# A change to a kernel

A Trainium2 kernel in raw Bass. Each change is traced through the code before it is run; then its result is given, and at the end why.

## The inputs

From the reference program:

~~~python
kernel_name = 'mk_macaron_d1_jaxref_r8_7b8864'
_drawn_inputs = setup_inputs
def setup_inputs(seed: int=0):
    np.random.seed(seed)
    _w = jnp.asarray
    def _L0_attn_setup():
        import jax, jax.numpy as jnp
        import numpy as np
        B, S, E, H, G = (2, 256, 256, 16, 4)
        D = E // H
        key = jax.random.key(seed)
        ks = jax.random.split(key, 7)
        scale = 1.0 / np.sqrt(E)
        x = jax.random.normal(ks[0], (B, S, E), dtype=jnp.float32)
        Wq = jax.random.normal(ks[1], (H, E, D), dtype=jnp.float32) * scale
        bq = jax.random.normal(ks[2], (H, D), dtype=jnp.float32) * 0.02
        Wk = jax.random.normal(ks[3], (G, E, D), dtype=jnp.float32) * scale
        bk = jax.random.normal(ks[4], (G, D), dtype=jnp.float32) * 0.02
        Wv = jax.random.normal(ks[5], (G, E, D), dtype=jnp.float32) * scale
        bv = jax.random.normal(ks[6], (G, D), dtype=jnp.float32) * 0.02
        return {'x': x, 'Wq': Wq, 'bq': bq, 'Wk': Wk, 'bk': bk, 'Wv': Wv, 'bv': bv}
    _L0_attn_in = _L0_attn_setup()
    def _L0_ffn_setup():
        import jax, jax.numpy as jnp
        import numpy as np
        H, I, E = (256, 512, 8)
        B, S = (2, 256)
        key = jax.random.key(seed)
        ks = jax.random.split(key, 5)
        scale = 0.02
        return {'hidden_states': jax.random.normal(ks[0], (B, S, H), dtype=jnp.float32), 'router_w': jax.random.normal(ks[1], (H, E), dtype=jnp.float32) * scale, 'gate_w': jax.random.normal(ks[2], (E, H, I), dtype=jnp.float32) * scale, 'up_w': jax.random.normal(ks[3], (E, H, I), dtype=jnp.float32) * scale, 'down_w': jax.random.normal(ks[4], (E, I, H), dtype=jnp.float32) * scale}
    _L0_ffn_in = _L0_ffn_setup()
    _d = {'L0_attn_x': _L0_attn_in['x'], 'L0_attn_Wq': _L0_attn_in['Wq'], 'L0_attn_bq': _L0_attn_in['bq'], 'L0_attn_Wk': _L0_attn_in['Wk'], 'L0_attn_bk': _L0_attn_in['bk'], 'L0_attn_Wv': _L0_attn_in['Wv'], 'L0_attn_bv': _L0_attn_in['bv'], 'L0_ffn_router_w': _L0_ffn_in['router_w'], 'L0_ffn_gate_w': _L0_ffn_in['gate_w'], 'L0_ffn_up_w': _L0_ffn_in['up_w'], 'L0_ffn_down_w': _L0_ffn_in['down_w']}
    _x0 = _d['L0_attn_x']
    _d['L0_attn_x'] = jax.random.normal(jax.random.fold_in(jax.random.key(seed), 1), (8, 256, 256), dtype=_x0.dtype)
    del _x0
    return _d
def setup_inputs(seed=0):
    import zlib
    import numpy as np
    out = dict(_drawn_inputs(seed))
    spreads = {}
    factors = {'L0_attn_bq': 8.0,
     'L0_attn_bk': 8.0,
     'L0_ffn_router_w': 4.376,
     'L0_ffn_gate_w': 4.08,
     'L0_ffn_up_w': 4.045,
     'L0_ffn_down_w': 4.043}
    for name, (base, spread) in spreads.items():
        noise = np.random.default_rng([zlib.crc32(name.encode()), seed]).standard_normal(out[name].shape)
        drawn = base * np.exp(spread * noise) if base else spread * noise
        out[name] = jnp.asarray(drawn.astype(out[name].dtype))
    for name, factor in factors.items():
        out[name] = (out[name] * factor).astype(out[name].dtype)
    return out
~~~

## The kernel

This version passes the check below. Parts that the changes do not touch are left out, as marked.

~~~python
from contextlib import ExitStack
import concourse.bass as bass
import numpy as np
from concourse import mybir
F32 = mybir.dt.float32
BF16 = mybir.dt.bfloat16
I32 = mybir.dt.int32
ALU = mybir.AluOpType
ACT = mybir.ActivationFunctionType
AX = mybir.AxisListType
P = 128
B, S, H = 8, 256, 256
T = B * S
NT = T // P
C = H // P
TB = S // P
NE, I = 8, 512
IC = I // P
BA = 5
TA = TB * BA
NO = 14
SUB = 32
NQ = P // SUB
NP = 2 * NE + 1
MIX = 15
NSB = NE + NO
NS = 2 * NE + NO
WE = 3 * C * I
NH, NG, D = 16, 4, 16
HG = NH // NG
PAD = 2 * T
EPS = 1e-5
RSQRT_MAGIC = float(0x5F3759DF)
NEG = -1e30
Q_PART = (0, 0, 0, 2, 1, 1)
K_PART = (2, 1, 0, 0, 0, 1)
KROWS = len(Q_PART) * D
EARLY = 3
WARM = 10
WARM_ARM = 8
WARM_REST = 6
DOUBLE = 5
FIRST_HALF = 2 * NG
AHEAD = NG + 3
SCORES = 3 * NG + 3
WARM_FRONT = 7
WARM_WAIT = 12
WARM_RANKS = 3
# ... lines 49 to 54 stand in the diff
SLOTS = 4
LOGIT_BANK = (3, 0, 0)
LOGIT_ROUNDS = ((0, 4), (4, 5), (5, 8))
SIDE = (0, 2)
SLOT_STEP = (5, 6)
FINAL = B - 1
NQV = 4
QW = 64
NQB = S // QW
LATE = NH // 4 * B - 8
PAIRS = NG // 2
LATE_PAIR = PAIRS * B - 3
EARLY_ROWS = 2
CONST = {"ident": P, "desc": NE, "lower": NE * NE, "srow": NSB, "base": NE, "end": NE, "over": NE, "prow": 1, "pick": 2 * P // 4}
CONST_AT = dict(zip(CONST, np.cumsum([0] + list(CONST.values())[:-1]).tolist()))
CONST_N = sum(CONST.values())
CONSTB = {"identb": P, "before": P, "ones": P, "iota": P, "toks": NT * 2, "mask": 2 * P}
CONSTB_AT = dict(zip(CONSTB, np.cumsum([0] + list(CONSTB.values())[:-1]).tolist()))
CONSTB_N = sum(CONSTB.values())
def split_partitions(a, n):
    (row, p), *cols = a.ap
    return bass.AP(a.tensor, a.offset, [[row * (p // n), n], [row, p // n], [1, int(np.prod([c for _, c in cols]))]])
def chunk(n):
    if n < FIRST_HALF:
        return divmod(n, 2)
    if n < 3 * NG:
        return n - FIRST_HALF, 2
    return divmod(n, 3)
def chunks(n, u):
    at = 3 * (n + AHEAD) + u
    return range(at, at + 1) if at < 3 * NG * B else ()
def tile_of(p):
    return p if p < MIX or p >= NP else 2 * NE if p == MIX else p - 1
def mixed(p):
    return p == MIX or p >= NP
def mixed_before(p):
    return (p > MIX) + max(p - NP, 0)
def constants():
    p = np.arange(P)
    f = np.zeros((P, CONST_N), np.float32)
    b = np.zeros((P, CONSTB_N), np.float32)
    def put(a, at, name, v):
        v = np.asarray(v, np.float32).reshape(-1, np.asarray(v).shape[-1])
        a[:, at[name]:at[name] + v.shape[1]] = v
    put(f, CONST_AT, "ident", np.eye(P))
    put(f, CONST_AT, "desc", NE - np.arange(NE)[None])
    put(f, CONST_AT, "lower", (np.arange(NE)[None, :] < np.arange(NE)[:, None]).reshape(1, -1))
    put(f, CONST_AT, "srow", np.arange(NSB)[None])
    put(f, CONST_AT, "base", P * np.arange(NE)[None])
    put(f, CONST_AT, "end", P * (np.arange(NE)[None] + 1))
    put(f, CONST_AT, "over", P * (NE - 1 - np.arange(NE)[None]))
    put(f, CONST_AT, "prow", p[:, None])
    col = np.arange(2 * P // 4)
    put(f, CONST_AT, "pick", (p[:, None] % P // 32 % TB == col[None] // NE % TB) &
        (p[:, None] % 32 // NE == col[None] // (TB * NE)) & (p[:, None] % NE == col[None] % NE))
    toks = np.zeros((P, NT, 2))
    toks[:, :, 0] = P * np.arange(NT)[None] - PAD
    toks[:, :, 1] = p[:, None]
    put(b, CONSTB_AT, "toks", toks.reshape(P, -1))
    put(b, CONSTB_AT, "identb", np.eye(P))
    put(b, CONSTB_AT, "before", p[:, None] < p[None, :])
    put(b, CONSTB_AT, "ones", np.ones((1, P)))
    put(b, CONSTB_AT, "iota", p[None, :])
    half = np.arange(QW)
    put(b, CONSTB_AT, "mask", np.tile(np.where(half[None, :] > half[:, None], NEG, 0.0), (P // QW, 2 * P // QW)))
    return f, b
def macaron(nc, x, wq, bq, wkv, bk, bv, router, wall, constf, constb, onerow,
            out):
    with ExitStack() as ctx:
        def sb(name, shape, dt=F32):
            return ctx.enter_context(nc.sbuf_tensor(name, shape, dt))
        def sem(name):
            return ctx.enter_context(nc.semaphore(name))
        def dram(name, shape, dt=F32):
            return nc.dram_tensor(name, shape, dt).ap()
        rows = dram("rows", (T, H))
        x2d = dram("x2d", (T, H))
        ffn_out = [x2d, out]
        W = sb("W", [P, NE * WE])
        xnrT = sb("xnrT", [P, C, S])
        wr = sb("wr", [P, C, NE])
        wrc = sb("wrc", [P, C, NE])
        wq_s = sb("wq_s", [P, C, NH * D])
        wkv_s = sb("wkv_s", [P, C, 2 * NG * D])
        bq_s = sb("bq_s", [P, 2])
        bk_s = sb("bk_s", [NG * D, 1])
        bv_s = sb("bv_s", [P, NG * D])
        cf = sb("cf", [P, CONST_N])
        cb = sb("cb", [P, CONSTB_N], BF16)
        bn = sb("bn", [P, NT, 6])
        mv = sb("mv", [P, NT, 2])
        ve = sb("ve", [P, NT])
        rs = sb("rs", [P, NT], I32)
        nw = sb("nw", [P, NT])
        lg = sb("lg", [P, NT, NE])
        sg = sb("sg", [P, NT, NE])
        pay = sb("pay", [P, NT, 3])
        eq = sb("eq", [P, NT, NE])
        pm = sb("pm", [P, NT])
        oh = sb("oh", [P, NT, NE], BF16)
        pr = sb("pr", [P, NT, 3])
        vals = sb("vals", [P, NT, NV], BF16)
        rk = sb("rk", [P, NT, NE])
        rg = sb("rg", [P, NT, NE])
        pa = sb("pa", [P, TA], BF16)
        pos = sb("pos", [P, NT])
        gone = sb("gone", [P, TA])
        na = sb("na", [P, 2, NE])
        rem = sb("rem", [P, 2, NE])
        no = sb("no", [P, NE], I32)
        lw = sb("lw", [P, NE, NE])
        bt = sb("bt", [P, 9, NE])
        tl = sb("tl", [P, NE], I32)
        eq4 = sb("eq4", [P, NQ, NE])
        ef4 = sb("ef4", [P, 2, NQ])
        widx = sb("widx", [P, NQ], I32)
        eg = sb("eg", [1, NO - 1, NE])
        ef = sb("ef", [1, 2, NO - 1])
        eoff = sb("eoff", [1, NO], I32)
        ip = sb("ip", [P, 3, NT], I32)
        jt = sb("jt", [P, NT])
        rb = sb("rb", [P, NT], BF16)
        J = sb("J", [P, NT, NSB], BF16)
        R1 = sb("R1", [P, NT, P], BF16)
        JV = sb("JV", [P, 2 * 3 * S], BF16)
        V1 = JV[:, 0:TA * NV * NE].rearrange("p (t k e) -> p t k e", t=TA, k=NV)
        sl = sb("sl", [P, NV, NSB])
        tf = sb("tf", [P, NSB])
        sidx = sb("sidx", [P, NS], I32)
# ... lines 184 to 190 stand in the diff
        views, at_ = {}, full
        for name, d in shapes:
            n = int(np.prod(d))
            names = "abc"[:len(d)]
            views[name] = area[:, at_:at_ + n].rearrange(f"p ({' '.join(names)}) -> p {' '.join(names)}",
                                                         **dict(zip(names, d)))
            at_ += n
        xt, q32, qr, xn, xnT, PT = (views[name] for name in ("xt", "q32", "qr", "xn", "xnT", "PT"))
        PTf = PT.rearrange("p a b -> p (a b)")
        qp = views["qp"].rearrange("p a b c -> p (a b c)").bitcast(BF16).rearrange(
            "p (r k i m q) -> p r k i m q", r=2, k=3, i=NQB, m=2)
        stage = area[:, half:half + NQ * WE].rearrange("p (q n) -> p q n", q=NQ)
        avg = area[:, 0:P]
        zeros = PTf[:, 4 * I:5 * I]
        def part(at, *shape):
            n = int(np.prod(shape))
            names = "abc"[:len(shape)]
            v = area[:, at:at + n]
            if len(shape) > 1:
                v = v.rearrange(f"p ({' '.join(names)}) -> p {' '.join(names)}",
                                **dict(zip(names, shape)))
            return v, at + n
        xg, used = part(0, XG, H)
        xT, used = part(used, 2, C, P)
        xs, used = part(used, 2, H)
        sil, used = part(used, 2, I)
        hT, used = part(used, 2, IC, P)
        ob, used = part(used, OB, H)
        kv32 = sb("kv32", [P, S])
        k32, vT = kv32[0:NG * D], kv32
# ... lines 221 to 227 stand in the diff
        mT = sb("mT", [NH // 2 * NQB, P], BF16)
# ... lines 229 to 235 stand in the diff
        rc = sb("rc", [P, TB, 2 * HG])
        at = sb("at", [P, TB, 2 * HG * D])
        bank = [ctx.enter_context(nc.psum_tensor(f"bank{i}", [P, 512], F32)) for i in range(8)]
        bankm = bank[6][:, 0:P].bitcast(BF16)
        def cst(name):
            return cf[:, CONST_AT[name]:CONST_AT[name] + CONST[name]]
        def cstb(name):
            return cb[:, CONSTB_AT[name]:CONSTB_AT[name] + CONSTB[name]]
        ident, identb = cst("ident"), cstb("identb")
        rsf = rs[:].bitcast(F32)
        s_x = [sem(f"s_x{b}") for b in range(B)]
        s_cf = sem("s_cf")
        s_wr = sem("s_wr")
        s_cb = sem("s_cb")
        s_zero = sem("s_zero")
        s_lt = sem("s_lt")
        s_lc = sem("s_lc")
        s_wc = sem("s_wc")
        s_aw = sem("s_aw")
        s_w = [sem(f"s_w{e}") for e in range(NE)]
        s_const = sem("s_const")
        s_one = sem("s_one")
        dve = sem("dve")
        pool = sem("pool")
        s_st = [sem(f"s_st{k}") for k in range(3)]
        s_rs = [sem(f"s_rs{k}") for k in range(3)]
        s_xn = sem("s_xn")
        s_xp = [sem(f"s_xp{k}") for k in range(3)]
        s_xs = [sem(f"s_xs{k}") for k in range(3)]
        s_rowa = sem("s_rowa")
        s_rowb = sem("s_rowb")
        s_ls = sem("s_ls")
        s_sg = [sem(f"s_sg{l}") for l in range(2)]
        s_pace = sem("s_pace")
        s_lp = [sem(f"s_lp{l}") for l in range(2)]
        s_ex = [sem(f"s_ex{l}") for l in range(2)]
        s_oh = [sem(f"s_oh{l}") for l in range(2)]
        s_ra = [sem(f"s_ra{l}") for l in range(2)]
        s_ja = [sem(f"s_ja{l}") for l in range(2)]
        s_sa = [sem(f"s_sa{l}") for l in range(2)]
        s_ia = [sem(f"s_ia{l}") for l in range(2)]
        s_nb = [sem(f"s_nb{l}") for l in range(2)]
        s_jj = [sem(f"s_jj{l}") for l in range(2)]
        s_jb = [sem(f"s_jb{l}") for l in range(2)]
        s_sb = [sem(f"s_sb{l}") for l in range(2)]
        s_ib = [sem(f"s_ib{l}") for l in range(2)]
        s_us = [sem(f"s_us{l}") for l in range(2)]
        f_g = [[sem(f"f_g{l}_{i}") for i in range(XG)] for l in range(2)]
        f_xl = [sem(f"f_xl{l}") for l in range(2)]
        f_s = [[sem(f"f_s{l}_{i}") for i in range(OB)] for l in range(2)]
        f_xp = [sem(f"f_xp{l}") for l in range(2)]
        f_xs = [sem(f"f_xs{l}") for l in range(2)]
        f_gp = [sem(f"f_gp{l}") for l in range(2)]
        f_up = [sem(f"f_up{l}") for l in range(2)]
        f_si = [sem(f"f_si{l}") for l in range(2)]
        f_h = [sem(f"f_h{l}") for l in range(2)]
# ... lines 292 to 307 left out
        a_qs = [sem(f"a_qs{i}") for i in range(QB)]
# ... lines 309 to 313 left out
        a_mq = [sem(f"a_mq{i}") for i in range(QB)]
# ... lines 315 to 318 left out
        a_os = sem("a_os")
        a_ot = sem("a_ot")
# ... lines 321 to 387 left out
        def ln_newton(k, i, seen, eng=nc.gpsimd):
            t0, t1 = tiles(k, i)
            v, r, n = ve[:, t0:t1], rsf[:, t0:t1], nw[:, t0:t1]
            eng.wait_ge(s_st[k], i + 1)
            if eng is nc.gpsimd:
# ... lines 393 to 423 left out
        def round_guess(b, eng, count, seen):
            eng.wait_ge(s_st[2], aggregated(b))
            v = of_round(ve[:], b)
            eng.tensor_scalar(v, of_round(mv[:, :, 1], b), EPS, None, ALU.add).then_inc(count, 1)
            seen[0] += 1
            eng.wait_ge(count, seen[0])
            eng.tensor_scalar(of_round(rs[:], b), of_round(ve[:].bitcast(I32), b), -0.5, RSQRT_MAGIC,
                              ALU.mult, ALU.add).then_inc(count, 1)
            seen[0] += 1
            eng.wait_ge(count, seen[0])
# ... lines 434 to 444 left out
        def ln_apply(b, eng=nc.vector, which=range(TB)):
            done, n = (s_rs[1], 1 + (b >= 1) + (b >= 2)) if b < 5 else (s_rs[2], b - 4)
            eng.wait_ge(done, n)
            if b >= 2:
                eng.wait_ge(s_xp[1], b - 1)
                eng.wait_ge(s_xn, TB * b)
            for i in which:
                t = TB * b + i
                eng.tensor_scalar(xn[:, b % 2, i, :], xt[:, t, :], mv[:, t, 0:1], rsf[:, t:t + 1],
                                  ALU.subtract, ALU.mult).then_inc(s_xn, 1)
        def ln_transpose(k, b, ps):
# ... lines 456 to 463 left out
            for i in range(TB):
                for c in range(C):
                    last = nc.tensor.transpose(o[:, c, i * P:(i + 1) * P],
                                               src[:, i, c * P:(c + 1) * P], ident)
            last.then_inc(s_xp[k], 1)
        def ln_evacuate(k, b, ps):
            nc.scalar.wait_ge(s_xp[k], b + 1)
            dst = xnT[:, b % 2] if k < 2 else xnrT[:]
            nc.scalar.copy(dst, ps[:].rearrange("p (c s) -> p c s", c=C)).then_inc(s_xs[k], 1)
# ... lines 473 to 511 left out
        def logits_turn(i):
# ... lines 513 to 516 left out
            a.copy(turned[:, i % 2, 0:P], bank[LOGIT_BANK[i]][:, 0:P]).then_inc(s_lc, 1)
# ... lines 518 to 541 left out
        def logits_tiles_copy(b, ps):
            a = nc.scalar
            a.wait_ge(s_lt, B + b + 1)
            a.copy(xnrT[:, 0, 0:P], ps[:, 0:P]).then_inc(s_lc, 1)
        def logits_tiles_pick(b, ps):
            pe = nc.tensor
            pe.wait_ge(s_lc, len(LOGIT_ROUNDS) + b + 1)
            pe.matmul(ps[:, S:S + TB * NE], xnrT[:, 0, 0:P], cst("pick")[:, 0:TB * NE],
                      start=True, stop=True).then_inc(s_lp[1], 1)
        def logits_copy(b, ps):
            a = nc.scalar
            a.wait_ge(s_lp[1], b + 1)
            a.copy(lg[:, TB * b:TB * b + TB], ps[:, 0:TB * NE].rearrange("p (t e) -> p t e", e=NE)).then_inc(s_ls, 1)
# ... lines 555 to 572 left out
        def rows_written(eng, phase):
            if phase == 0:
                eng.wait_ge(s_rowa, 16 * BA)
            else:
                eng.wait_ge(s_rowb, 16 * (B - BA))
        def write_rows(eng, b):
            eng.wait_ge(a_x3, PAIRS * (b + 1))
            eng.dma_start(rows[S * b:S * b + S, :].rearrange("(t p) f -> p t f", p=P),
# ... lines 581 to 642 left out
        def rest_places(l, seen, ranks):
# ... lines 644 to 660 left out
            mark(v.tensor_scalar(bt[:, 4, :], bt[:, 0, :], float(NQ), None, ALU.min), seen)
            link(v.tensor_scalar(bt[:, 5, :], bt[:, 1, :], float(NQ), None, ALU.min), seen)
# ... lines 663 to 714 left out
        def rest_experts(l, seen):
            v = nc.vector
            link(v.tensor_tensor(eq4[:], bt[:, 1, :].unsqueeze(1).to_broadcast([P, NQ, NE]),
                                 cst("srow")[:, 0:NQ].unsqueeze(2).to_broadcast([P, NQ, NE]), ALU.is_le), seen)
# ... lines 719 to 725 left out
            link(v.tensor_scalar(ef[:, 1, :], ef[:, 0, :], float(NE - 1), float(WE), ALU.min, ALU.mult), seen)
# ... lines 727 to 731 left out
        def first_ranks_pe(l, ranks, counts):
# ... lines 733 to 738 left out
            for s in range(1, TA):
                last = pe.matmul(ranks[:, s * NE:n], cstb("ones"), o2[:, 0:n - s * NE],
                                 start=False, stop=(s == TA - 1))
            last.then_inc(s_ra[l], 1)
        def first_counts_pe(ps):
            for t in range(TA):
                nc.tensor.matmul(ps[:, NV * NE:NV * NE + NE], cstb("ones"), oh[:, t, :],
# ... lines 746 to 756 left out
        def rest_ranks_pe(l, ranks):
# ... lines 758 to 762 left out
            for s in range(1, NT - TA):
                pe.matmul(ranks[:, TA * NE + s * NE:P], cstb("ones"), o2[:, 0:n - s * NE],
                          start=False, stop=(s == NT - TA - 1))
            for t in range(TA, NT):
                last = pe.matmul(ranks[:, P + NE:P + 2 * NE], cstb("ones"), oh[:, t, :],
# ... lines 768 to 777 left out
        def tiles_over(eng, l):
            eng.wait_ge(s_us[l], 3)
            return eng.value_load(eoff[0:1, NO - 1:NO], min_val=0, max_val=NO - 1)
# ... lines 781 to 793 left out
        def load_group(q):
            nc.gpsimd.indirect_dma_start(
                stage[:, q, :], None, wall, bass.IndirectOffsetOnAxis(ap=widx[:, q:q + 1], axis=0)).then_inc(s_sw, 16)
# ... lines 797 to 839 left out
        def zero_rows(p):
# ... lines 841 to 843 left out
            p.dma_start(x2d[0:S, :].rearrange("(t p) f -> p t f", p=P),
                        zeros.rearrange("p (t f) -> p t f", t=TB)).then_inc(s_plain, 16)
        def ffn_pool(l, seen):
# ... lines 847 to 853 left out
            for j in range(1, NP - 1 if l == 0 else NP):
# ... lines 855 to 870 left out
                if STAGE <= j < STAGE + NQ:
# ... lines 872 to 880 left out
        def weights_at(k):
            return nc.tensor.value_load(eoff[0:1, bass.ds(k, 1)], min_val=0, max_val=(NE - 1) * WE)
        def tile_bank(l, n):
            return bank[1 if l == 1 and n == 0 else 5]
        def ffn_transpose(l, n):
# ... lines 886 to 889 left out
            for c in range(C):
                last = pe.transpose(tile_bank(l, n)[:, c * P:(c + 1) * P],
                                    xs[:, n % 2, c * P:(c + 1) * P], ident)
            last.then_inc(f_xp[l], 1)
        def ffn_transpose_hidden(l, n):
# ... lines 895 to 899 left out
            for i in range(IC):
                last = pe.transpose(bank[4][:, i * P:(i + 1) * P], hh[:, n % 2, i * P:(i + 1) * P], ident)
            last.then_inc(f_hp[l], 1)
        def ffn_gate_up(l, j, off):
# ... lines 904 to 908 left out
            for m, done in ((0, f_gp), (1, f_up)):
                ps = bank[2 * m + j % 2]
                for c in range(C):
                    w = (m * C + c) * I
                    if j == MIX:
                        for q in range(NQ):
                            last = pe.matmul(ps[SUB * q:SUB * q + SUB, :], xT[:, j % 2, c, SUB * q:SUB * q + SUB],
                                             stage[:, q, w:w + I], start=(c == 0), stop=(c == C - 1),
# ... lines 917 to 931 left out
        def ffn_down(l, n, off):
# ... lines 933 to 940 left out
            for i in range(IC):
                at = 2 * C * I + i * H
                if n == MIX:
                    for q in range(NQ):
                        last = pe.matmul(y[SUB * q:SUB * q + SUB, :], hT[:, n % 2, i, SUB * q:SUB * q + SUB],
                                         stage[:, q, at:at + H], start=(i == 0), stop=(i == IC - 1),
                                         tile_position=(0, SUB * q))
                else:
                    last = pe.matmul(y, hT[:, n % 2, i, :],
                                     W[:, bass.ds(off + at, H)] if mixed(n) else W[:, off + at:off + at + H],
# ... lines 951 to 978 left out
        def ffn_pe(l):
            pe = nc.tensor
            offs = [(tile_of(j) % NE) * WE for j in range(NP)]
            for j in range(NP):
# ... lines 983 to 992 left out
                if j == MIX:
                    pe.wait_ge(s_sw, 16 * NQ * (l + 1))
# ... lines 995 to 1010 left out
        def ffn_act(l):
            a = nc.scalar
            def copy_tile(n):
# ... lines 1014 to 1016 left out
                a.copy(xT[:, n % 2], tile_bank(l, n)[:, 0:H].rearrange("p (c s) -> p c s", c=C)).then_inc(f_xs[l], 1)
            def copy_hidden(n):
                a.wait_ge(f_hp[l], mixed_before(n) + 1)
                a.wait_ge(f_y[l], n - 1)
                a.copy(hT[:, n % 2], bank[4][:].rearrange("p (i s) -> p i s", i=IC)).then_inc(f_hs[l], 1)
# ... lines 1022 to 1144 left out
        def a_proj_q(b, ps=(bank[7], bank[7]), halves=(0, 1)):
# ... lines 1146 to 1148 left out
            for m in halves:
                for c in range(C):
                    last = pe.matmul(ps[m][:, m * S:(m + 1) * S], wq_s[:, c, m * P:(m + 1) * P],
                                     xnT[:, b % 2, c, :], start=(c == 0), stop=(c == C - 1))
                last.then_inc(a_q, 1)
        def a_proj_kv(b, ps=bank[6]):
            for c in range(C):
                last = nc.tensor.matmul(ps[:, 0:S], wkv_s[:, c, :], xnT[:, b % 2, c, :],
                                        start=(c == 0), stop=(c == C - 1))
            last.then_inc(a_kv, 1)
        def a_vt_act(b, ps=bank[6]):
# ... lines 1160 to 1163 left out
            a.copy(vT[NG * D:P], ps[NG * D:P, 0:S]).then_inc(a_vt, 1)
        def a_vt_pe(b, ps=bank[6]):
            nc.tensor.wait_ge(a_vt, b + 1)
            nc.tensor.wait_ge(a_k32, b + 1)
            for i in range(TB):
                last = nc.tensor.transpose(ps[:, S + i * NG * D:S + (i + 1) * NG * D],
                                           vT[NG * D:P, i * P:(i + 1) * P], ident[NG * D:P, NG * D:P])
            last.then_inc(a_vp, 1)
        def a_split_act(b, ps=(bank[7], bank[7])):
# ... lines 1173 to 1175 left out
            for m in range(2):
                a.wait_ge(a_q, 2 * b + (m + 1 if ps[0] is not ps[1] else 2))
                last = a.activation(q32[:, :, m, :], ps[m][:, m * S:(m + 1) * S].rearrange("p (i q) -> p i q", i=NQB),
# ... lines 1179 to 1183 left out
        def a_high_q(b):
            a = nc.scalar
            if b >= 2:
                a.wait_ge(a_qs[(b - 2) % QB], stacks_written(b - 2))
            a.wait_ge(a_q32, b + 1)
            a.copy(qp[:, b % 2, 0], q32[:]).then_inc(a_qh, 1)
        def a_high_k(b):
            a = nc.scalar
            a.wait_ge(a_k32, b + 1)
            a.copy(kp[:, b % 2, 0], k32[:]).then_inc(a_qh, 1)
        def a_split_act3(b):
            a = nc.scalar
            a.wait_ge(a_qr, 2 * b + 1)
            a.copy(qp[:, b % 2, 1], qr[:]).then_inc(a_qm, 1)
            a.wait_ge(a_qr, 2 * b + 2)
            a.copy(kp[:, b % 2, 1], kr[:]).then_inc(a_qm, 1)
        def a_split_dve(b, ps=bank[6]):
            a_split_k(b, ps)
            a_split_v(b, ps)
        def a_split_k(b, ps=bank[6]):
            v = nc.vector
            v.wait_ge(a_kv, b + 1)
            if b >= 1:
                v.wait_ge(a_qr, 2 * b)
            v.tensor_scalar(k32[:], ps[0:NG * D, 0:S], bk_s[:], None, ALU.add).then_inc(a_k32, 1)
        def a_keys_act(b, ps):
            a = nc.scalar
            a.wait_ge(a_kv, b + 1)
            a.wait_ge(a_qr, 2 * b)
            a.activation(k32[:], ps[0:NG * D, 0:S], ACT.Identity, bias=bk_s[:]).then_inc(a_k32, 1)
        def a_split_v(b, ps=bank[6]):
            v = nc.vector
            v.wait_ge(a_vp, b + 1)
            v.tensor_tensor(V[:, b % VB, :, :, 0:D],
                            ps[:, S:S + TB * NG * D].rearrange("p (t g d) -> p t g d", t=TB, g=NG),
                            bv_s[:].rearrange("p (g d) -> p g d", g=NG).unsqueeze(1).to_broadcast([P, TB, NG, D]),
                            ALU.add).then_inc(a_v, 1)
        def a_split_dve2(b, v=nc.vector):
            a_rest_q(b, v)
            a_rest_k(b, v)
        def a_rest_q(b, v=nc.vector):
            v.wait_ge(a_qh, 2 * b + 1)
            if b >= 1:
                v.wait_ge(a_ql, 2 * b)
            v.tensor_tensor(qr[:], q32[:], qp[:, b % 2, 0], ALU.subtract).then_inc(a_qr, 1)
        def a_rest_k(b, v=nc.vector):
            v.wait_ge(a_qh, 2 * b + 2)
            v.tensor_tensor(kr[:], k32[:], kp[:, b % 2, 0], ALU.subtract).then_inc(a_qr, 1)
        def a_split_dve3(b, v=nc.vector):
            v.wait_ge(a_qm, 2 * b + 1)
            v.tensor_tensor(qp[:, b % 2, 2], qr[:], qp[:, b % 2, 1], ALU.subtract).then_inc(a_ql, 1)
            v.wait_ge(a_qm, 2 * b + 2)
            v.tensor_tensor(kp[:, b % 2, 2], kr[:], kp[:, b % 2, 1], ALU.subtract).then_inc(a_ql, 1)
        def a_stack_q(eng, b, part):
            r = b % QB
            if b >= QB and part == 0:
                eng.wait_ge(a_st, 3 * NG * (b - QB + 1))
            eng.wait_ge((a_qh, a_qm, a_ql)[part], 2 * b + 1)
            third = qp[:, b % 2, part].rearrange("p i m q -> p (i m q)")
            for k in [k for k, q in enumerate(Q_PART) if q == part]:
                eng.dma_start(Qs[k * D:k * D + D, r].rearrange("d h i n -> d (h i n)"), third).then_inc(a_qs[r], 16)
        def a_first_q(eng, part, half):
            i0 = NQB // 2 * (1 - half)
            eng.wait_ge((a_qh, a_qm, a_ql)[part], 1)
            third = qp[:, 0, part, i0:i0 + NQB // 2].rearrange("p i m q -> p (i m q)")
            for k in [k for k, q in enumerate(Q_PART) if q == part]:
                eng.dma_start(Qs[k * D:k * D + D, 0, :, i0:i0 + NQB // 2].rearrange("d h i n -> d h (i n)"),
                              third).then_inc((a_qa, a_qs[0])[half], 16)
        def a_stack_k(eng, b, part, done=None):
            r = b % QB
# ... lines 1254 to 1265 stand in the diff
        def a_max_row(sp, b):
            r = b % QB
            sp.wait_ge(a_ms, b + 1)
            sp.dma_start(Qs[KROWS:KROWS + 1, r].rearrange("o h i n -> o (h i n)"), mT[:]).then_inc(a_mq[r], 16)
        def a_max_pe(n):
            pe = nc.tensor
            m, u = chunk(n)
            b, g = divmod(m, NG)
            r = b % QB
            if n == 0:
                pe.wait_ge(s_plain, 16 * (1 + K_PART.count(1)))
                pe.wait_ge(a_qa, 16 * (len(Q_PART) + len(K_PART) - K_PART.count(1)))
            elif n == FIRST_HALF or b > 0 and g == 0 and u == 0:
                pe.wait_ge(a_qs[r], stacks_written(b))
            if n >= 2:
                pe.wait_ge(a_am, n - 1)
            o = bank[3 + n % 2]
            for h in range(2):
# ... lines 1284 to 1290 stand in the diff
                      cstb("mask")[:, 0:2 * w].rearrange("p (h k) -> p h k", h=2),
                      start=False, stop=True).then_inc(a_a, 1)
        def a_max_dve(n):
            v = nc.vector
            m, u = chunk(n)
            b, g = divmod(m, NG)
            v.wait_ge(a_a, n + 1)
            o = bank[3 + n % 2][:].rearrange("p (h k) -> p h k", h=2)
            out = mxa[:, b % 2, 2 * g:2 * g + 2]
            if u == 2:
                v.tensor_reduce(out[:, :, 0], o[:, :, 2 * QW:3 * QW], AX.X, ALU.max)
            v.tensor_reduce(out[:, :, 3 - u], o[:, :, 0:(4 - u) * QW], AX.X, ALU.max).then_inc(a_am, 1)
        def a_neg_dve(b):
            v = nc.vector
            v.wait_ge(a_am, 3 * NG * (b + 1))
            if b >= 1:
                v.wait_ge(a_mp, b)
            v.tensor_scalar(nmx[:], mxa[:, b % 2], -1.0, None, ALU.mult).then_inc(a_nm, 1)
        def a_neg_pe(b):
            pe = nc.tensor
            pe.wait_ge(a_nm, b + 1)
            pe.transpose(bankm[0:NH // 2 * NQB, 0:P], nmx[:].rearrange("p h i -> p (h i)"), identb).then_inc(a_mp, 1)
        def a_neg_copy(b):
            v = nc.vector
            v.wait_ge(a_mp, b + 1)
            if b >= 1:
                v.wait_ge(a_mq[(b - 1) % QB], 16 * ((b - 1) // QB + 1))
            v.tensor_copy(mT[:], bankm[0:NH // 2 * NQB, 0:P]).then_inc(a_ms, 1)
        def a_scores(n, u):
            pe = nc.tensor
            b, g = divmod(n, NG)
            r = b % QB
            if g == 0 and u == 0:
                pe.wait_ge(a_mq[r], 16 * (b // QB + 1))
            if n >= 1:
                pe.wait_ge(a_e, 3 * (n - 1) + u + 1)
# ... lines 1327 to 1333 stand in the diff
        def a_exp(n, u):
            a = nc.scalar
            a.wait_ge(a_st, 3 * n + u + 1)
            if u == 0 and n >= 2:
                a.wait_ge(a_o, n - 1)
            a.activation(PT[:, n % 2, u * 512:(u + 1) * 512], bank[u][:], ACT.Exp,
                         scale=D ** -0.5).then_inc(a_e, 1)
        def a_mask(n):
            p = nc.gpsimd
            for u in (0, 2):
                src = PT[:, n % 2, 512 * u:512 * u + 512].rearrange("p (h q) -> p h q", h=HG)
                p.wait_ge(a_e, 3 * n + u + 1)
                p.affine_select(out=src, in_=src, compare_op=ALU.is_ge, fill=0.0, base=0,
                                pattern=[[0, HG], [1, P]], channel_multiplier=-1).then_inc(a_pm, 1)
        def a_values(n):
            pe = nc.tensor
            b, g = divmod(n, NG)
            pe.wait_ge(a_pm, 2 * n + 2)
            pe.wait_ge(a_v, b + 1)
            if n >= 1:
                pe.wait_ge(a_os, n)
            c0 = (n % 2) * S
            early = PT[:, n % 2, 0:1024].rearrange("p (u h q) -> p h u q", u=2, h=HG)
            for h in range(HG):
                pe.matmul(bank[5][32 * h:32 * h + 32, c0:c0 + S].rearrange("p (u q) -> p u q", u=2),
                          V[:, b % VB, 0, g, :], early[:, h], start=True, stop=False, tile_position=(0, 32 * h))
            for h in range(HG):
                last = pe.matmul(bank[5][32 * h:32 * h + 32, c0 + P:c0 + S], V[:, b % VB, 1, g, :],
                                 PT[:, n % 2, 1024 + h * P:1024 + (h + 1) * P], start=False, stop=True,
                                 tile_position=(0, 32 * h))
            last.then_inc(a_o, 1)
# ... lines 1365 to 1373 stand in the diff
            pe = nc.tensor
            pe.wait_ge(a_os, 2 * k + 2)
            if k > LATE_PAIR:
                pe.wait_ge(a_x3, k - 1)
            elif k == LATE_PAIR:
                pe.wait_ge(a_am, 3 * NG * B)
                pe.wait_ge(a_x3, k - 1)
            elif k >= 1:
                pe.wait_ge(a_x3, k)
# ... lines 1383 to 1389 stand in the diff
        def a_heads_sum(k, seen):
            nc.vector.wait_ge(a_ot, k + 1)
            mark(nc.vector.reciprocal(rc[:], heads(k)[:, :, :, D]), seen)
        def a_heads_div(k, seen):
            nc.vector.wait_ge(dve, seen[0])
            mark(nc.vector.tensor_tensor(at[:].rearrange("p t (h d) -> p t h d", h=2 * HG), heads(k)[:, :, :, 0:D],
                                         rc[:].unsqueeze(3).to_broadcast([P, TB, 2 * HG, D]), ALU.mult), seen)
        def a_heads_add(k, seen):
            b, m = divmod(k, PAIRS)
            nc.vector.wait_ge(dve, seen[0])
            w = 2 * HG * D
            xs = xt[:, TB * b:TB * b + TB, w * m:w * (m + 1)]
            nc.vector.tensor_tensor(xs, xs, at[:], ALU.add).then_inc(a_x3, 1)
        def owners(n):
            v = nc.vector
            t = tile_of(n)
            tok = tf[:, t - NE:t - NE + 1]
            v.tensor_scalar(own[:, n % 2, 0:P], cstb("iota"), tok, None, ALU.is_equal)
            v.tensor_scalar(own[:, n % 2, P:S], cstb("iota"), float(P), tok, ALU.add, ALU.is_equal).then_inc(s_own, 1)
        def rest_pe(n, first):
            pe = nc.tensor
            pe.wait_ge(s_own, n - (NP - 2) + 1)
            pe.wait_ge(f_o[0], n + 1)
            for i in range(TB):
                last = pe.matmul(bank[0][:, i * H:(i + 1) * H], own[:, n % 2, i * P:(i + 1) * P], ob[:, n % OB, :],
                                 start=first and i == 0, stop=not first and i == TB - 1)
            if not first:
                last.then_inc(s_rest, 1)
        def rest_dve(seen):
            v = nc.vector
            v.wait_ge(s_x[0], 32)
            v.wait_ge(s_rest, 1)
            first = xt[:, 0:TB, :]
            link(v.tensor_tensor(first, first, bank[0][:].rearrange("p (t f) -> p t f", t=TB), ALU.add), seen)
        def attention_pe():
            pe = nc.tensor
            warm(WARM_ARM)
            pe.wait_ge(s_st[1], 1)
            warm(WARM_REST)
            pe.wait_ge(s_aw, 16 * 5)
            ln_transpose(1, 0, PRO_T[0])
            a_proj_q(0, PRO_Q[0])
            a_proj_kv(0, PRO_KV[0])
            warm(WARM_REST)
            pe.wait_ge(a_qr, 2)
            warm(WARM_REST)
            ln_transpose(1, 1, PRO_T[1])
            a_vt_pe(0, PRO_KV[0])
            warm(2)
            a_proj_q(1, PRO_Q[1])
            a_proj_kv(1, PRO_KV[1])
            ln_transpose(1, 2, PRO_T[2])
            warm(2, bank[0])
            pe.wait_ge(s_one, 16)
            for n in range(3 * AHEAD):
                a_max_pe(n)
# ... lines 1446 to 1527 left out
        def _(sp):
            for b in range(B):
                sp.dma_start(xt[:, TB * b:TB * b + TB, :],
                             x[S * b:S * b + S, :].rearrange("(t p) f -> p t f", p=P)).then_inc(s_x[b], 16)
            def load_expert(e):
                n = WE // 3
                for m in range(3):
                    sp.dma_start(W[:, e * WE + m * n:e * WE + (m + 1) * n],
# ... lines 1536 to 1538 left out
            for e in range(EARLY, NE):
                sp.wait_ge(s_pace, e - EARLY + 1)
                load_expert(e)
            for dst, src in ((wq_s[:], wq.rearrange("(c p) e -> p c e", p=P)),
                             (wkv_s[:], wkv.rearrange("(c p) e -> p c e", p=P)),
                             (bq_s[:], bq), (bk_s[:], bk), (bv_s[:], bv)):
                sp.dma_start(dst, src).then_inc(s_aw, 16)
            sp.wait_ge(s_most, 1)
            sp.wait_ge(f_up[0], MIX + 1)
            for b in range(B):
                if b == 1:
                    sp.wait_ge(s_fin[0], 1)
                sp.dma_start(xt[:, TB * b:TB * b + TB, :],
                             x2d[S * b:S * b + S, :].rearrange("(t p) f -> p t f", p=P)).then_inc(s_x[b], 16)
            sp.dma_start(Ks[KROWS:KROWS + 1].rearrange("o r g s -> o (r g s)"), onerow).then_inc(s_one, 16)
            a_first_q(sp, 0, 0)
            a_first_q(sp, 1, 0)
            a_first_q(sp, 2, 0)
            a_stack_k(sp, 0, 2)
            a_first_q(sp, 0, 1)
            a_first_q(sp, 1, 1)
            a_first_q(sp, 2, 1)
            a_stack_q(sp, 1, 0)
            a_stack_q(sp, 1, 1)
            a_stack_k(sp, 1, 1)
            a_stack_q(sp, 1, 2)
            a_stack_k(sp, 1, 2)
            a_max_row(sp, 0)
            a_stack_q(sp, 2, 0)
            a_stack_k(sp, 2, 0)
            a_stack_q(sp, 2, 1)
            a_stack_k(sp, 2, 1)
            a_stack_q(sp, 2, 2)
            a_stack_k(sp, 2, 2)
            for b in range(B):
                if b + 1 < B:
                    a_max_row(sp, b + 1)
                if b + 3 < B:
                    a_stack(sp, b + 3)
        @block.gpsimd
        def _(p):
# ... lines 1580 to 1583 left out
            nc.gpsimd.memset(V[:, :, :, :, D:D + 1], 1.0).then_inc(s_const, 1)
# ... lines 1585 to 1589 left out
            a_stack_k(p, 0, 1, s_plain)
# ... lines 1591 to 1616 left out
        def _(a):
# ... lines 1618 to 1637 left out
            a_stack_k(a, 0, 0)
# ... lines 1639 to 1645 left out
            a_stack_k(a, 1, 0)
# ... lines 1647 to 1655 left out
            for n in range(NG * B):
# ... lines 1657 to 1680 left out
                if g == 3 and b >= 1:
                    logits_copy(b - 1, bank[6][:, S:])
# ... lines 1683 to 1787 left out
                    route_choice(1, 0, seen, (0, 1))
                if n == LATE + 2:
                    route_choice(1, 0, seen, (2,))
                    first_values(1, seen)
                if n == LATE + 3:
                    first_ranks(1, seen, bank[4])
            normalise(1, 0)
            a_heads_sum(PAIRS * B - 1, seen)
            a_heads_div(PAIRS * B - 1, seen)
            a_heads_add(PAIRS * B - 1, seen)
            ffn_dve(1, seen)
        @block.tensor
        def _(pe):
            pe.wait_ge(s_zero, 1)
            for i in range(WARM_FRONT):
                pe.matmul(bank[3][:], R1[:, 0, :], R1[:, 0:4, :].rearrange("p t r -> p (t r)"), start=True, stop=True)
            pe.wait_ge(s_cf, 16)
            for b in range(B):
                if b >= 2:
                    pe.wait_ge(s_xs[0], b - 1)
                ln_transpose(0, b, bank[6 + b % 2])
                if b == 0:
                    centre_pe()
                elif b == BA + 1:
                    logits_pick(1)
                    logits_first(b - 1)
                else:
                    logits_first(b - 1)
                if b == BA:
                    logits_pick(0)
                if b == BA + 1:
                    pe.wait_ge(s_cb, 16)
                    first_ranks_pe(0, bank[5], bank[1])
                if b == B - 1:
                    first_slots_pe(0, bank[1])
            logits_first(B - 1)
            warm(WARM_WAIT // 2, bank[2])
            logits_pick(2)
            warm(WARM_WAIT // 2, bank[2])
            ffn_pe(0)
def kernel(**inputs):
    import concourse.bacc as bacc
    from concourse.bass_utils import run_bass_kernel_spmd
    a = {k: np.asarray(v) for k, v in inputs.items()}
    cf, cbf = constants()
    import ml_dtypes
    wq = a["L0_attn_Wq"].reshape(NH // 2, 2, H, D).transpose(2, 1, 3, 0).reshape(H, -1)
    bq = a["L0_attn_bq"].reshape(NH // 2, 2, D).transpose(1, 2, 0).reshape(2, P)
    arrays = {
        "x": a["L0_attn_x"].reshape(T, H),
        "wq": np.ascontiguousarray(wq),
        "bq": np.ascontiguousarray(bq.T),
        "wkv": np.concatenate([a["L0_attn_Wk"].transpose(1, 2, 0).reshape(H, -1),
                               a["L0_attn_Wv"].transpose(1, 0, 2).reshape(H, -1)], 1),
        "bk": np.ascontiguousarray(a["L0_attn_bk"].T).reshape(NG * D, 1),
        "bv": np.ascontiguousarray(np.broadcast_to(a["L0_attn_bv"].reshape(1, -1), (P, NG * D))),
        "router": a["L0_ffn_router_w"],
# ... lines 1845 to 1851 stand in the diff
            for n, v in arrays.items()]
    out = nc.dram_tensor("out", (T, H), F32, kind="ExternalOutput").ap()
    macaron(nc, *args, out)
    r = run_bass_kernel_spmd(nc, [arrays], core_ids=[0])
    return r.results[0]["out"].reshape(B, S, H)
~~~

## The check

Each version is built for the chip and then run in the instruction-level simulator with its race detector on. The run must end, and the outputs must be finite and agree with the reference within bounds. A version can fail by a data race, a semaphore race, a deadlock, NaN or inf, wrong values, a read of memory that it has not written, or a refusal by the build. The simulator fills memory that was never written with NaN and refuses most reads of bytes that still belong to an earlier tile.

## Change 1, to the kernel above

~~~diff
--- before.py
+++ after.py
@@ -49,6 +49,7 @@
 PHASE_TILES = ((0, TA), (TA, NT))
 NV = 11
 XG, OB, QB, VB = NE, 4, 3, 4
+KB = QB + 1
 FIRST_B = (6, 6)
 FIRST = 5
 STAGE = 8
@@ -184,7 +185,7 @@
         gidx = sb("gidx", [P, NS], I32)
         ms = sb("ms", [P, 3, NS])
         half = QB * NH * S // 2
-        full = QB * (NH + NG) * S // 2
+        full = half + KB * NG * S // 2
         shapes = (("xt", (NT, H)), ("q32", (NQB, 2, QW)), ("qr", (NQB, 2, QW)), ("qp", (2, 3, S)), ("xn", (2, TB, H)),
                   ("xnT", (2, C, S)), ("PT", (2, 3 * 512)))
         area = sb("area", [P, full + sum(int(np.prod(d)) for _, d in shapes)])
@@ -221,7 +222,7 @@
         kr = sb("kr", [NG * D, S])
         kp = JV[0:NG * D, 0:2 * 3 * S].rearrange("p (r k s) -> p r k s", r=2, k=3)
         Qs = area[:, 0:half].bitcast(BF16).rearrange("p (r h i n) -> p r h i n", r=QB, h=NH // 2, i=NQB)
-        Ks = area[:, half:full].bitcast(BF16).rearrange("p (r h s) -> p r h s", r=QB, h=NG)
+        Ks = area[:, half:full].bitcast(BF16).rearrange("p (r h s) -> p r h s", r=KB, h=NG)
         V = sb("V", [P, VB, TB, NG, 2 * D])
         mxa = sb("mxa", [P, 2, NH // 2, NQB])
         nmx = sb("nmx", [P, NH // 2, NQB], BF16)
@@ -229,7 +230,7 @@
         fin = sb("fin", [1, 2])
         hh = PTf[:, 4 * I:6 * I].rearrange("p (r i) -> p r i", r=2)
         J1 = PTf[:, 0:NT * NV * NSB // 2].bitcast(BF16).rearrange("p (t k j) -> p t k j", t=NT, k=NV)
-        OT = sb("OT", [P, 4, S])
+        OT = sb("OT", [P, 2, S])
         wide = xnrT[:].rearrange("p c s -> p (c s)")[:, 0:C * SLOTS * 32].rearrange("p (c q n) -> p c q n", c=C, q=SLOTS)
         turned = OT
         own = xnrT
@@ -1254,12 +1255,15 @@
             eng.wait_ge((a_qh, a_qm, a_ql)[part], 2 * b + 2)
             third = kp[:, b % 2, part]
             for k in [k for k, q in enumerate(K_PART) if q == part]:
-                eng.dma_start(Ks[k * D:k * D + D, r].rearrange("d g s -> d (g s)"), third).then_inc(
+                eng.dma_start(Ks[k * D:k * D + D, b % KB].rearrange("d g s -> d (g s)"), third).then_inc(
                     done or (a_qs[r] if b else a_qa), 16)
         def a_stack(sp, b):
-            for part in range(3):
-                a_stack_q(sp, b, part)
-                a_stack_k(sp, b, part)
+            a_stack_k(sp, b, 0)
+            a_stack_q(sp, b, 0)
+            a_stack_k(sp, b, 1)
+            a_stack_q(sp, b, 1)
+            a_stack_q(sp, b, 2)
+            a_stack_k(sp, b, 2)
         def stacks_written(b):
             n = 16 * (len(Q_PART) + len(K_PART))
             return n * (b // QB) + (16 * len(Q_PART) if b % QB == 0 else n)
@@ -1284,7 +1288,7 @@
                 for i, at in (((3, 0),), ((2, 0),), ((1, 0), (0, 2 * QW)))[u]:
                     w = QW * (i + 1)
                     pe.matmul(o[:, 2 * P * h + at:2 * P * h + at + w], Qs[0:KROWS, r, 2 * g + h, i, :],
-                              Ks[0:KROWS, r, g, 0:w], start=(h == 0 and at == 0), stop=False)
+                              Ks[0:KROWS, b % KB, g, 0:w], start=(h == 0 and at == 0), stop=False)
             diagonal = (slice(3 * QW, 4 * QW), slice(2 * QW, 3 * QW), slice(QW, 3 * QW))[u]
             w = diagonal.stop - diagonal.start
             pe.matmul(o[:].rearrange("p (h k) -> p h k", h=2)[:, :, diagonal], identb,
@@ -1327,7 +1331,7 @@
             i0, k0 = ((0, 0), (2, 0), (2, P))[u]
             for h in range(2):
                 o = bank[u][:, h * S:(h + 1) * S].rearrange("p (m i q) -> p i m q", m=2, i=2)
-                last = pe.matmul(o, Ks[0:KROWS + 1, r, g, k0:k0 + P],
+                last = pe.matmul(o, Ks[0:KROWS + 1, b % KB, g, k0:k0 + P],
                                  Qs[0:KROWS + 1, r, 2 * g + h, i0:i0 + 2].rearrange("p i (m q) -> p i m q", m=2),
                                  start=True, stop=True)
             last.then_inc(a_st, 1)
@@ -1365,9 +1369,9 @@
         def a_values_copy(n):
             a = nc.scalar
             a.wait_ge(a_o, n + 1)
-            if n >= 4:
-                a.wait_ge(a_ot, n // 2 - 1)
-            a.copy(OT[:, n % 4, :], bank[5][:, (n % 2) * S:(n % 2) * S + S]).then_inc(a_os, 1)
+            if n >= 2:
+                a.wait_ge(a_ot, n // 2)
+            a.copy(OT[:, n % 2, :], bank[5][:, (n % 2) * S:(n % 2) * S + S]).then_inc(a_os, 1)
         def heads_bank(k):
             return bank[3] if k >= LATE_PAIR and k % 2 else bank[7]
         def a_heads_pe(k):
@@ -1383,7 +1387,7 @@
             for i in range(TB):
                 for m in range(2):
                     at_ = (2 * i + m) * P
-                    last = pe.transpose(heads_bank(k)[:, at_:at_ + P], OT[:, (2 * k + m) % 4, i * P:(i + 1) * P], ident)
+                    last = pe.transpose(heads_bank(k)[:, at_:at_ + P], OT[:, m, i * P:(i + 1) * P], ident)
             last.then_inc(a_ot, 1)
         def heads(k):
             return heads_bank(k)[:].rearrange("p (t h d) -> p t h d", t=TB, h=2 * HG)
@@ -1845,7 +1849,7 @@
         "wall": np.concatenate([a[n].reshape(NE, -1, P, a[n].shape[-1]).transpose(0, 2, 1, 3).reshape(NE * P, -1)
                                 for n in ("L0_ffn_gate_w", "L0_ffn_up_w", "L0_ffn_down_w")], 1),
         "constf": cf, "constb": cbf.astype(ml_dtypes.bfloat16),
-        "onerow": np.ones((1, QB * NG * S), ml_dtypes.bfloat16),
+        "onerow": np.ones((1, KB * NG * S), ml_dtypes.bfloat16),
     }
     nc = bacc.Bacc("TRN2", target_bir_lowering=False, num_devices=1)
     args = [nc.dram_tensor(n, v.shape, mybir.dt.from_np(v.dtype), kind="ExternalInput").ap()
~~~

### Trace

1. The diff, hunk by hunk.
 - `KB = QB + 1` gives 4 key slots; the queries keep 3.
 - `full = half + KB * NG * S // 2` moves every view carved after the keys (xt, q32, qr, qp, xn, xnT, PT).
 - `Ks` gets `r=KB`.
 - `OT` shrinks from 4 slots to 2.
 - `a_stack_k` writes slot `b % KB`; `a_stack` issues k0 q0 k1 q1 q2 k2.
 - `a_max_pe` and `a_scores` read `Ks[..., b % KB, ...]`.
 - `a_values_copy` waits `a_ot >= n // 2` from n=2 and writes slot `n % 2`; `a_heads_pe` reads slot `m`.
 - `onerow` has KB * NG * S elements.

2. Space. `area` held 7680 + 11776 = 19456 floats and now holds 8192 + 11776 = 19968, so it grows by 512 * 4 = 2048 bytes per partition. `OT` loses 2 * 256 * 4 = 2048 bytes. The sum is unchanged, and nothing arises there.

3. Key slots. Is slot reuse ordered, now that K part 0 is issued before Q part 0, which carries `eng.wait_ge(a_st, 3 * NG * (b - QB + 1))`?
 - b=3 writes slot 3, which no earlier batch used.
 - b=4 writes slot 0, last read by the scores and maxima of batch 0. SP has already passed `a_stack(3)`, whose Q wait is `a_st >= 12`, which means all scores of batch 0 are complete.
 - b=7 writes slot 3 of batch 3; `a_stack(6)` waited `a_st >= 48`, the end of batch 3.
 - The maxima precede the scores through `a_max_row(b)`.
 The preceding stack's wait covers the slot exactly, thanks to the fourth slot.

4. Counts on `a_qs`. Could an early K increment of batch 4 on `a_qs[1]` satisfy a wait meant for batch 1 (192)? SP issues `a_max_row(2)` before `a_stack(4)`. That needs `a_ms >= 3`, so the maxima of batch 2 have run, and in PE order these come after the wait of batch 1. For b=3 on `a_qs[0]`: 96 from the first halves plus 192 is 288, which is `stacks_written(3) = 192 + 96`. The totals agree.

5. The ones row. `Ks[KROWS:KROWS + 1]` now has 4 * 4 * 256 = 4096 elements, and `onerow` has KB * NG * S = 4096. All four slots receive ones before `pe.wait_ge(s_one, 16)` is passed. Shapes match.

6. `OT`. Copy n=2 waits `a_ot >= 1`, so pair 0 has been transposed out of slots 0 and 1; n=3 waits 1; n=4 waits 2; n=31 waits 15, covering pair 14. `a_heads_pe(k)` reads slots 0 and 1 for n=2k and 2k+1, after `a_os >= 2k + 2`. Data order holds. `turned[:, i % 2, 0:P]` needs only two slots. Could it deadlock? `a_values(3)` waits `a_os >= 3`, so `a_heads_pe(0)` must stand before it on PE. The PE and ACT loops are left out, so this stays open.

7. The moved views, in floats of `area`.
 - The FFN parts: xg 2048, xT 512, xs 512, sil 1024, hT 1024, ob 1024, ending at 6144 = `half`. They are untouched.
 - `stage` is `area[:, half:half + NQ * WE]`, with WE = 3 * 2 * 512 = 3072, so 6144 to 18432. It does not move.
 - `xt` was 7680 to 11776 and is now 8192 to 12288.
 - `PT` was 16384 to 19456 and is now 16896 to 19968. `J1` takes 1936 of it, to 18832, and `hh` starts at 18944, past the end of `stage`. These two stay disjoint from each other, and `hh` stays clear of `stage`.
 `xt` has moved relative to a fixed `stage`, so the lines that write one while the other is live decide.

8. Who writes `xt` during the FFN? SP runs:
 `sp.wait_ge(s_most, 1)`
 `sp.wait_ge(f_up[0], MIX + 1)`
 then the DMA of b=0 into `xt[:, 0:2, :]`; only for b == 1 does it add `sp.wait_ge(s_fin[0], 1)`. So batch 0's 512 floats are written when gate and up of tile 15 (MIX) have completed.
 Before: floats 7680 to 8192. Group q=0 of `stage` is 6144 to 9216, so this is offset 1536 to 2048, the up weights (m=1, c=1 has w = (2 + 1) * 512 = 1536). `f_up[0] >= 16` is the completion of their last reader.
 After: floats 8192 to 8704, which is offset 2048 to 2560 of group 0.

9. Who reads offset 2048 to 2560? `ffn_down` has `at = 2 * C * I + i * H` = 2048 + 256 i, and for n == MIX the matmul takes `stage[:, q, at:at + H]`. With q=0: i=0 reads 2048 to 2304, i=1 reads 2304 to 2560. These are exactly the bytes that the DMA now overwrites, on all 128 partitions. The matmul needs hT of tile 15, which comes from the activated gate times up; it therefore runs after `f_up[0]` reaches 16. That wait orders the DMA after gate/up only.

10. Does `s_most` close it? Its increment is in a left-out line. The printed lines show its role indirectly: `rest_pe` adds tiles NP-2 = 15 and 16 to batch 0 from `ob` in SBUF, and `rest_dve` waits `s_x[0] >= 32`, so the reload of batch 0 is meant to run before those tiles are finished. The separate wait on `f_up[0]` would serve nothing if `s_most` already followed tile 15's down projection. No printed semaphore (`f_y`, `f_o`) from `ffn_down(0, 15)` reaches SP before this DMA. The Trainium skill's architecture page says that engines synchronise only through semaphores, and its DMA page says that DMA engines only consume their queues, with any wait taken by the issuing sequencer. Nothing orders the write with the matmul's read.

11. Batches 1 to 7 and the ones row come after `s_fin[0]` in SP order, which holds for the end of phase 0 as far as its name and place show. The collision is confined to batch 0's 512 floats.

12. Weighing. The key ring, counts and `OT` data order close; a stall from the smaller `OT` would lie in unseen orders and in the attention that follows. The conflict of the DMA into `xt[:, 0:2, :]` with `stage[:, 0, 2048:2560]` arises at the end of the first FFN, earlier than any of these. It is an unordered write against a read, which the race detector should report before wrong values are compared. The forecast is a data race.

Verdict before the run: it fails with a data race (chance of passing: 7 in 100).

### Result

The version failed with a data race.

~~~text
RaceCondition: Single-core race (core 0)
WRITE(area) without proper synchronization with prior op READ(area) which is PE instruction #519, but this WRITE is only synchronized with PE instructions through #498. The current op is SDMA packets on HWDGE queue of SP (qSPDynamicHW) engines 0,1,2,3,4,5,6,7,8,9,10,11,12,13,14,15 (#37 on engine 0).
Prior Instruction I-5586 :  PE Matmult wait:S[f_o0]>=14 out=[dt.float32@bank7_set:[[512, 32], [1, 256]]] in=[dt.float32@area_set+8192:[[19968, 128], [1, 256]], dt.float32@area_set+4608:[[19968, 128], [1, 32]]] start_tensor_calc=True stop_tensor_calc=False tile_size=(128, 32) tile_position=(0, 0) 
Current Instruction I-96 :  SP DMACopy wait:S[f_up0]>=16 out=[dt.float32@area_set+8192:[[19968, 128], [256, 2], [1, 256]]] in=[dt.float32@x2d_set:[[256, 128], [32768, 2], [1, 256]]] queue=qSPDynamicHW mode=Copy oob_is_err=True cce_op=AluOpType.bypass single_packet=False ant_dge_precooked=True  update:S[s_x0]+=16
~~~

## Trying a fix

Step 9 found it: SP I-96 writes `area` from 8192 after `f_up0` >= 16, while PE I-5586, down(0, 15), i=0, q=0, reads weights at 8192 and hT at 4608. This repair orders that DMA after the down projection; `f_y[0]` counts it.

~~~diff
--- before.py
+++ after.py
@@ -1549,5 +1549,5 @@
                 sp.dma_start(dst, src).then_inc(s_aw, 16)
             sp.wait_ge(s_most, 1)
-            sp.wait_ge(f_up[0], MIX + 1)
+            sp.wait_ge(f_y[0], MIX + 1)
             for b in range(B):
                 if b == 1:
~~~

`copy_hidden(n)` reuses an hT slot after `f_y[l]` >= n - 1, so one count stands for one finished down projection and 16 covers tile 15, hence every read of `stage`. The residual needs batch 0 only after tiles 15 and 16, so a cycle is unlikely. The larger risk was hidden until now: with two `OT` slots, `a_values(3)` stalls if `a_heads_pe(0)` stands behind it in the left-out PE loop. Chance of passing: 66 in 100.

The patched version passed the check.

The run confirms the patch, which cures the fault (not run on a chip), and the two-slot `OT` did not stall. The increment of `f_y` is left out; its count was inferred from `copy_hidden`. "every read of `stage`" is too wide: `16 * NQ * (l + 1)` shows reads in phase 1 too. Given up is the reload's overlap with tile 15's down projection. Carving `xt` at `half`, with `Ks` behind it, is another place, untested.

## Why change 1 failed

A DMA reload into shared bytes that a compute engine reads has to wait for the last such read of the bytes that it hits. Before the change these were up weights, so the `f_up[0]` wait sufficed; the move put down weights there. A chip is exposed to the same fault: engines are ordered only by semaphores (the Trainium skill, "Trainium Architecture — The Big Picture"), so x2d rows may replace down weights before PE reads them. Not run there.

The trace in hindsight. Steps 8 and 9 decided it and hold. Step 10 rested on the left-out increment of `s_most`; the message settles that it does not order this pair. Step 11 took `s_fin[0]` from its name and place. Step 6 left the smaller `OT` open on unseen PE and ACT loops; the patched version keeps that `OT` and passes, so no deadlock follows there in the run. The key ring and its counts also pass unchanged.

To carry over. When a resized buffer shifts some views of a shared area while an overlapping view keeps its base, recompute which bytes each early write hits, and check that its wait covers the last reader of those bytes, not of the bytes it used to hit.
